# A change to a kernel

A Trainium2 kernel in Tile. Each change is traced through the code before it is run; then its result is given, and at the end why.

## The inputs

From the reference program:

~~~python
kernel_name = 'mk_gnn_resnorm_d2_gnn_256_fa9d8e'
~~~

The reference program's inputs, by name, type and shape:

~~~text
x: float32 [20000, 256]
src: int32 [340000]
dst: int32 [340000]
edge_type_8: int32 [340000]
L0_gnn_W1: float32 [8, 256, 256]
L0_gnn_self_w1: float32 [256, 256]
L0_gnn_b1: float32 [256]
L0_gnn_W2: float32 [8, 256, 256]
L0_gnn_self_w2: float32 [256, 256]
L0_gnn_b2: float32 [256]
L1_gnn_W: float32 [256, 256]
L1_gnn_a_l: float32 [1, 4, 64]
L1_gnn_a_r: float32 [1, 4, 64]
~~~

## The kernel

This version passes the check below. Parts that the changes do not touch are left out, as marked.

~~~python
from contextlib import ExitStack
import concourse.bass as bass
import concourse.tile as tile
from concourse import mybir
from concourse.bass import ds
from concourse.masks import make_identity
from concourse._compat import with_exitstack
F32 = mybir.dt.float32
BF16 = mybir.dt.bfloat16
I32 = mybir.dt.int32
I16 = mybir.dt.int16
FP16 = mybir.dt.float16
# ... lines 13 to 15 left out
DVE = mybir.EngineType.DVE
# ... lines 17 to 19 left out
P = 128
# ... lines 21 to 26 left out
T = 15
LEN = P + 5
DROP = LEN - P
ROWS = 8 * T
SLOTS = T * DROP
CH = T * LEN
T3 = 17
TH = (T + 1) // 2
BN = P // 2
HOME = BN - 3
CARRY = 12
AHEAD = 21
QS = 2
# ... lines 40 to 61 left out
):
    nc = tc.nc
    N, D = x.shape
# ... lines 65 to 70 left out
    last = N - (NB - 1) * P
# ... lines 72 to 74 left out
    TC = NT // P
# ... lines 76 to 80 left out
    NC = -(-COLS // T)
    RAW = min(30, NC // 2)
    CS = QS * LEN
# ... lines 84 to 86 left out
    assert tail > DROP * T and N * 512 < 2 ** 24
    SR = D + H
# ... lines 89 to 97 left out
    mid = T / 2
    lows = [max(0, int(HOME + slope * (t - mid) - 3.5 - 0.5 * vary * abs(t - mid) ** 0.5)) for t in range(T)]
    ends = [min(P, int(HOME + slope * (t + 1 - mid) + 5 + 0.5 * vary * abs(t + 1 - mid) ** 0.5)) for t in range(T)]
    HOME_LAST = int(HOME + slope * (tail / 2 / LEN - mid))
    lows[0], lows[T - 1], ends[T - 1] = 0, max(lows[T - 1], P - 21), P
    windows = list(zip(lows, ends))
    assert all(a <= b for (_, b), (a, _) in zip(windows, windows[1:]))
    halves = [(0, TH), (TH, T)]
# ... lines 106 to 149 left out
    def rows(i):
        return last if i == NB - 1 else P
    def tiles_of(b):
        return min(T3, -(-(last * T3 + BN) // P)) if b == NB - 1 else T3
    def load_weights(pool, w, own, bias):
        wt = pool.tile([P, 2, R + 1, D], F32, name="wt", bufs=1)
        for k in range(2):
            nc.scalar.dma_start(wt[:, k, :R, :], w[:, k * P:(k + 1) * P, :].rearrange("r p o -> p r o"))
            nc.scalar.dma_start(wt[:, k, R, :], own[k * P:(k + 1) * P, :])
# ... lines 159 to 189 left out
        rs = pool.tile([P, 1], F32, name="rs")
# ... lines 191 to 193 left out
    def load_types(pool, w, own):
        wt = pool.tile([P, 2, R + 1, D], F32, name="wt", bufs=1)
        for k in range(2):
            nc.scalar.dma_start(wt[:, k, :R, :], w[:, k * P:(k + 1) * P, :].rearrange("r p o -> p r o"))
            nc.scalar.dma_start(wt[:, k, R, :], own[k * P:(k + 1) * P, :])
# ... lines 199 to 230 left out
    def split_in(sp):
# ... lines 232 to 238 left out
        for i in range(NB + 1):
            if i + 2 < NB:
                vs[i + 2] = load(i + 2)
            if old:
                n, b, left, s = old
                nc.scalar.copy(s[:n, 1], left[:n])
# ... lines 245 to 248 left out
            if old:
                nc.vector.tensor_sub(s[:n, 2], left[:n], s[:n, 1])
                nc.sync.dma_start(xs[b * P:b * P + n], s[:n].rearrange("p k d -> p (k d)"))
                old = None
            if i < NB:
                left = sp.tile([P, D], F32, name="rest")
                nc.vector.tensor_sub(left[:m], v[:m], t[:m, 0])
                old = m, i, left, t
            yield
    def hr_parts(pool, row):
        n = row.shape[0]
        parts = row[:, SR + H:].bitcast(BF16).rearrange("p (k h) -> p k h", k=3)
        left = row[:, D:SR]
        for k in range(3):
            nc.vector.tensor_copy(parts[:, k], left)
            if k < 2:
                rest = pool.tile([n, H], F32, name=f"rest{k}")
                nc.vector.tensor_sub(rest, left, parts[:, k])
                left = rest
# ... lines 268 to 271 left out
        for of in (xs, h2s):
# ... lines 273 to 295 left out
    def load_ends(pool, keep):
        ends_of = [(pool if i else keep).tile([1, NC], I32, name=f"ends{i}") for i in range(3)]
        f = NC - 1
        for i, (c, z) in enumerate(((0, 0), (CH // 2, tail // 2), (CH - 1, tail - 1))):
# ... lines 300 to 303 left out
    def place_frames(ends_of, to):
        first, mid, end = ends_of
        nc.vector.memset(first[:, 0:1], 0)
# ... lines 307 to 311 left out
        nc.vector.tensor_tensor(to, mid, first, op=ALU.min)
# ... lines 313 to 315 left out
        return first
    def edges(k, keep, pools, ps, words):
# ... lines 318 to 327 left out
        def flat(of, q, n, none, e, after=0):
# ... lines 329 to 354 left out
        for name, of in zip(("hi", "lo"), words):
# ... lines 356 to 371 left out
        for t, (a, b) in enumerate(windows):
            nc.gpsimd.memset(edge[:, 0, t::T], float(a))
            nc.gpsimd.memset(edge[:, 1, t::T], float(R * (b - a)))
        pick = pool.tile([1, 15 * T], F32, name="pick")
        nc.gpsimd.memset(pick, 0.0)
        nc.gpsimd.memset(pick[:, 7 * T:8 * T], 1.0)
# ... lines 378 to 381 left out
        own = keep.tile([P, CS], BF16, name="ownloops")
        nc.vector.memset(own, 0.0)
# ... lines 384 to 386 left out
        for a in range(8):
            nc.tensor.matmul(pb[z, :NQ], pick[:, (7 - a) * T:(15 - a) * T], ff[:, a::8], start=(a == 0), stop=False)
# ... lines 389 to 407 left out
        for s, (q, n) in enumerate(slices):
# ... lines 409 to 425 left out
            at = pool.tile([P, QS, LEN], F32, name="at")[z, :n]
            nc.vector.scalar_tensor_tensor(at, fd, float(R), ft, op0=ALU.mult, op1=ALU.add)
            if s and tick():
                yield
            nc.vector.tensor_tensor(at, at, rat0[z, q:q + n].unsqueeze(2).to_broadcast([ROWS, n, LEN]), op=ALU.subtract)
# ... lines 431 to 434 left out
            same = pool.tile([P, QS, LEN], BF16, name="same")[z, :n]
# ... lines 436 to 445 left out
            by = pool.tile([P, QS, LEN], BF16, name="by")[z, :n]
# ... lines 447 to 451 left out
            nc.vector.tensor_scalar(v, at, 1.0, 0.0, op0=ALU.add, op1=ALU.max)
# ... lines 453 to 487 left out
            nc.vector.tensor_single_scalar(v, at, 1.0, op=ALU.add)
# ... lines 489 to 507 left out
            for x in range(2):
                over = pool.tile([P, QS, LEN], BF16, name="over")[z, :n]
                if x:
                    nc.vector.tensor_scalar(over, at, lims[z, 1:2], None, op0=ALU.is_ge)
                else:
                    nc.vector.tensor_single_scalar(over, at, 0.0, op=ALU.is_lt)
# ... lines 514 to 535 left out
            owns = own[z, :f].rearrange("p (q l) -> p q l", l=LEN)
# ... lines 537 to 566 left out
            out_ = pool.tile([P, QS, P], BF16, name="same")[z, :n]
# ... lines 568 to 631 left out
        for of, name in ((odd, "pr"), (own, "pl")):
            pt = ps.tile([P, 512], F32, name=name)
            for c in range(0, CS, 512):
                n = min(512, CS - c)
                nc.tensor.matmul(pt[0:1, :n], ones16, of[:, c:c + n], start=(c == 0), stop=(c + n == CS))
            sums.append(pt[0:1, :min(512, CS)])
        yield
        nc.vector.tensor_tensor(step[:, 1], firsts, k["bases"], op=ALU.subtract)
        nc.vector.tensor_single_scalar(step[:, 1], step[:, 1], float(CARRY - 1), op=ALU.is_gt)
        wide = pool.tile([1, 1], F32, name="wide")
        nc.vector.tensor_reduce(wide, step.rearrange("p a j -> p (a j)"), op=ALU.add, axis=AX.X)
        yield
        short = pool.tile([1, 1], F32, name="short")
        nc.vector.tensor_single_scalar(short, firsts[:, NC - 2:NC - 1], float(N - P), op=ALU.is_gt)
        nc.vector.tensor_add(wide, wide, short)
        wrongs = pool.tile([1, 1], F32, name="wrongs")
        nc.vector.tensor_reduce(wrongs, sums[0], op=ALU.add, axis=AX.X)
        yield
        many = pool.tile([1, 1], F32, name="many")
        nc.vector.tensor_reduce(many, sums[1], op=ALU.add, axis=AX.X)
        nc.vector.tensor_single_scalar(many, many, float(N), op=ALU.not_equal)
        nc.vector.tensor_add(wide, wide, wrongs)
        nc.vector.tensor_add(bad, wide, many)
        yield
    def node_of(bases, j, most=N - 1):
        return nc.values_load(bases[0:1, j:j + 1], engines=[SP], min_val=0, max_val=most,
                              skip_runtime_bounds_check_because=NODE)
    def by_chunks(table, ahead, k, pools, weights, load, use, side, pace, last, ranks, raw=0, parts=None):
        gp, sp, ps, pi, sums = pools
        wt, b3 = weights
        idx, code = k["idx"], k["code"]
        count = [T] * (NC - 1) + [COLS - (NC - 1) * T]
        tiles = [(j, t) for j in range(NC) for t in range(count[j])]
        got, loaded, hot, loop = {}, {}, {}, {}
        def gather(u):
            g, of = gp.tile([P, 3 * D], BF16, name="g"), table
            if tiles[u][0] < raw:
                g, of = g[:, :2 * D].bitcast(F32), x
            elif parts:
                for _ in parts:
                    pass
            got[u] = g
            nc.gpsimd.indirect_dma_start(
                out=g, out_offset=None, in_=of,
                in_offset=bass.IndirectOffsetOnAxis(ap=idx[:, u:u + 1], axis=0))
        def codes(c, n):
            return code[:, c:c + n]
        def compare_raw(j, q):
            h, f = q // 2, q * TH // 2
            m = min(TH // 2, T - f)
            w, c = R * widths[h], j * T + f
            s = sp.tile([P, TH, w], BF16, name=f"s{h}").rearrange("p t w -> p (t w)").bitcast(F32)
            s = hot[j, q] = s.rearrange("p (t w) -> p t w", w=w)
            nc.vector.tensor_tensor(s[:, :m], pi[:, 1:w + 1].unsqueeze(1).to_broadcast([P, m, w]),
                                    codes(c, m).unsqueeze(2).to_broadcast([P, m, w]), op=ALU.is_equal)
        def compare(j, h):
            f, e = halves[h]
            w, c = R * widths[h], j * T + f
            if j >= NC or f >= count[j]:
                return
            m = min(e, count[j]) - f
            s = hot[j, h] = sp.tile([P, TH, w], BF16, name=f"s{h}")
            nc.vector.tensor_tensor(s[:, :m], pi[:, 1:w + 1].unsqueeze(1).to_broadcast([P, m, w]),
                                    codes(c, m).unsqueeze(2).to_broadcast([P, m, w]), op=ALU.is_equal)
        def loop_marks(j):
            if j >= NC:
                return
            a = sp.tile([SLOTS, P], BF16, name="la")
            nc.vector.tensor_tensor(a, pi[:SLOTS, :P], k["node"][:, j:j + 1].to_broadcast([SLOTS, P]), op=ALU.is_equal)
            b = sp.tile([SLOTS, R], BF16, name="lb")
            nc.vector.tensor_tensor(b, pi[:SLOTS, :R], k["type"][:, j:j + 1].to_broadcast([SLOTS, R]), op=ALU.is_equal)
            loop[j] = a, b
        def loop_hots(j):
            if j >= NC:
                return
            a, b = loop.pop(j)
            x = WIDE + 1 + 3 * NK + j % 2 * R
            po = pi[:, x:x + R]
            nc.tensor.matmul(po, a, b, start=True, stop=True, skip_group_check=True)
            s = sp.tile([P, 2 * BN * R], BF16, name="lm", bufs=1)
            s = s.bitcast(F32) if raw and j < raw + 2 else s[:, :BN * R]
# ... lines 713 to 727 stand in the diff
            s = hot[j, t // n][:, t % n, :]
            for q in range(2):
                f, g = max(b, q * BN), min(e, (q + 1) * BN)
                if f < g:
                    yield q, f - q * BN, g - q * BN, s[:, R * (f - b):R * (g - b)]
        first_end = max(t for t in range(T) if windows[t][0] < BN)
        def evacuate(j, a, q, to):
            for h in range(2):
                o = to[:, h, :, q * BN:(q + 1) * BN]
                i = a[h, q].rearrange("p n r -> p r n")
                if h and q:
                    nc.vector.tensor_copy(o, i)
                else:
                    nc.scalar.copy(o, i)
        def make(j, to, rows_):
            pm = ps.tile([P, 512], F32, name="pm")
            for h in range(2):
                if rows_.dtype == F32:
                    nc.tensor.transpose(pm[:, D + h * P:D + (h + 1) * P], rows_[:, h * P:(h + 1) * P], ident)
                    continue
                for x in range(3):
                    nc.tensor.matmul(pm[:, D + h * P:D + (h + 1) * P], rows_[:, x * D + h * P:x * D + (h + 1) * P],
                                     identb, start=(x == 0), stop=(x == 2))
            ot = sp.tile([P, 2, P], F32, name="ot")
            nc.scalar.copy(ot.rearrange("p h n -> p (h n)"), pm[:, D:])
            yield
            yield
            yield
            p = pm[:, :D]
            for h in range(2):
                nc.tensor.matmul(p, ot[:, h, :], wt[:, h, R, :], start=(h == 0), stop=False)
            yield
            nc.tensor.matmul(p, ones3, b3, start=False, stop=False)
            for i in range(2 * R):
                nc.tensor.matmul(p, to[:, i % 2, i // 2, :P], wt[:, i % 2, i // 2, :], start=False,
                                 stop=(i == 2 * R - 1))
                if i % 2 and i < 2 * R - 1:
                    yield
            after = use(j, p, loaded.pop(j)[1])
            using.append([after, next(after)])
        making, using = [], []
        def make_on():
            if making and next(making[0], making) is making:
                making.pop(0)
        def use_on():
            if using and not (using[0][1] and ranks.pending):
                using[0][1] = next(using[0][0], using)
                if using[0][1] is using:
                    using.pop(0)
        for u in range(min(ahead, len(tiles))):
            gather(u)
        for j in range(min(2, NC)):
            loaded[j] = load(j)
        if raw:
            for q in range(4):
                compare_raw(0, q)
        else:
            compare(0, 0)
        while "ready" not in k:
            next(side)
        loop_marks(0)
        loop_hots(0)
        to = old = None
        a = {}
        for u, (j, t) in enumerate(tiles):
            n = count[j]
            if u + ahead < len(tiles):
                gather(u + ahead)
            if t == 0:
                a = {}
                old, to = to, sums[j % 2]
                if j + 2 < NC:
                    loaded[j + 2] = load(j + 2)
                if j >= raw:
                    compare(j, 1)
            if 0 < j < raw and t % (TH // 2) == 0 and t < T - TH // 2:
                compare_raw(j, t // (TH // 2) + 1)
            if t == T - TH // 2 and j + 1 < raw:
                compare_raw(j + 1, 0)
            if t == TH - 2:
# ... lines 808 to 827 stand in the diff
                    if j and q == 0:
                        at = nc.values_load(k["steps"][0:1, j - 1:j], engines=[DVE], min_val=0, max_val=P - 1,
                                            skip_runtime_bounds_check_because=NODE)
                        first = to[:, :, :, :CARRY].rearrange("p h r n -> p (h r) n")
                        nc.vector.tensor_add(first, first, old[:, :, :, ds(at, CARRY)].rearrange("p h r n -> p (h r) n"))
            make_on()
            if t == n - 1:
                making.append(make(j, to, loaded[j][0]))
            if pace(u) and not ranks.over:
                next(side, None)
            use_on()
        while making or using:
            make_on()
            if ranks.over or using and using[0][1] and ranks.pending:
                next(side, None)
            use_on()
        for _ in side if last else range(12):
            if not last:
                next(side, None)
    def rounds(words):
        with tc.tile_pool(name="pi", bufs=1, space=PSUM) as cps, tc.tile_pool(name="rows", bufs=1) as keep, \
                tc.tile_pool(name="rg", bufs=AHEAD + 1) as gp, \
                tc.tile_pool(name="rs", bufs=2) as sp, tc.tile_pool(name="rw", bufs=1) as wp, \
                tc.tile_pool(name="rp", bufs=1, space=PSUM) as ps, tc.manual_schedule():
            k = {}
            ranks = ordered(keep, k)
            parts = split_rows()
            first = heads(k, keep, wp, ps, words, parts)
            next(first)
            pi = cps.tile([P, WIDE + 1 + 3 * NK + 2 * R], F32, name="pi")
            coded = wp.tile([P, H, HF], F32, name="prod").rearrange("p h f -> p (h f)")[:, :3 * NK]
            nc.gpsimd.iota(coded.rearrange("p (k j) -> p k j", j=3), pattern=[[1, NK], [STEP, 3]], base=0,
                           channel_multiplier=0, allow_small_or_imprecise_dtypes=True)
            nc.vector.tensor_copy(pi[:, WIDE + 1:WIDE + 1 + 3 * NK], coded)
            nc.vector.tensor_copy(pi[:, :WIDE], wide_iota)
            nc.vector.memset(pi[:, WIDE:WIDE + 1], 0.0)
            sums = [wp.tile([P, 2, R, P + CARRY], F32, name=f"to{i}") for i in range(2)]
            for to in sums:
                nc.vector.memset(to[:, :, :, P:], 0.0)
            pools = gp, sp, ps, pi, sums
            side = order(ranks, ps, pi, words)
            round_one(k, pools, wp, first, parts, side, ranks)
            round_two(k, pools, wp, side, ranks)
    def heads(k, keep, wp, ps, words, parts):
        biases = [wp.tile([3, D], BF16, name=f"b3{i}") for i in range(2)]
        k["b3"] = biases
        pools = [None]
        rest = edges(k, keep, pools, ps, words)
        with tc.tile_pool(name="edges", bufs=1) as cp:
            pools[0] = cp
            next(rest)
            loaded = [wp.tile([3, D], F32, name=f"bt{i}") for i in range(2)]
            for bt, bias in zip(loaded, (b1, b2)):
                nc.scalar.dma_start(bt, bias.unsqueeze(0).to_broadcast([3, D]))
            while "ready" not in k:
                next(rest)
                yield
            for of, bt in zip(biases, loaded):
                yield from bias_parts(wp, of, bt)
            while next(rest) != "pause":
                yield
        with tc.tile_pool(name="fill", bufs=1) as fp:
            yield from fill_rows(fp)
        for i, _ in enumerate(parts):
            yield
            if i % 2:
                yield
        with tc.tile_pool(name="edges", bufs=1) as cp:
            pools[0] = cp
            yield from rest
        yield from ends_weights(k, wp)
    def order(ranks, ps, pi, words):
        with tc.tile_pool(name="rank", bufs=2) as op:
            yield from ranks.rank(op, ps, pi[:, WIDE:WIDE + 1])
        with tc.tile_pool(name="order", bufs=2) as op:
            yield from ranks.places(op, ps)
            yield from ranks.write(op, ps, pi)
        ranks.over = True
        yield
        with tc.tile_pool(name="unpack", bufs=2) as up:
            yield from ranks.unpack(up, ps, *words)
    def ends_weights(k, wp):
        wt = k["wgt"] = wp.tile([P, 2, SR + H], F32, name="wgt")
        nc.scalar.dma_start(wt[:, :, :D], wg.rearrange("(k p) o -> p k o", p=P))
        al = wp.tile([P, 2, H, HF], F32, name="al")
        nc.scalar.dma_start(al[:, 0], a_l.to_broadcast([P, H, HF]))
        nc.scalar.dma_start(al[:, 1], a_r.to_broadcast([P, H, HF]))
        yield
        yield
        yield
        for i in range(2):
            for s, c in ((1, D), (0, SR)):
                prod = wp.tile([P, H, HF], F32, name="prod")
                nc.vector.tensor_mul(prod, wt[:, i, :D].rearrange("p (h f) -> p h f", h=H), al[:, s])
                nc.vector.tensor_reduce(wt[:, i, c:c + H], prod, op=ALU.add, axis=AX.X)
                yield
    def load_rows(sp, table, at):
        r = sp.tile([P, 3 * D], BF16, name="own", bufs=4)
        nc.sync.dma_start(r, table[ds(at, P), :])
        return r
    def round_one(k, pools, wp, first, parts, side, ranks):
        _, sp, ps, _, _ = pools
        weights = load_types(wp, w1, self1), k["b3"][0]
        def load(j):
            if j < RAW + 2:
                r = sp.tile([P, 3 * D], BF16, name="own", bufs=4)[:, :2 * D].bitcast(F32)
                nc.sync.dma_start(r, x[ds(node_of(k["bases"], j, N - P), P), :])
                return r, None
            return load_rows(sp, xs, node_of(k["bases"], j)), None
        def steps():
            for _ in first:
                yield
            for _ in side:
                yield
        def use(j, p, _):
            h = sp.tile([P, 3, D], BF16, name="h3")
            nc.scalar.activation(h[:, 0, :], p, AF.Relu)
            left = sp.tile([P, D], F32, name="left")
            nc.vector.scalar_tensor_tensor(left, p, 0.0, h[:, 0, :], op0=ALU.max, op1=ALU.subtract)
            yield
            nc.scalar.copy(h[:, 1, :], left)
            yield
            nc.vector.tensor_sub(h[:, 2, :], left, h[:, 1, :])
            yield
            nc.sync.dma_start(h2s[ds(node_of(k["bases"], j), P), :], h.rearrange("p k d -> p (k d)"))
        by_chunks(xs, AHEAD, k, pools, weights, load, use, steps(),
                  lambda u: not ranks.begun or (u % 5 < 3 if ranks.placed else u % 4), False, ranks, RAW, parts)
    def round_two(k, pools, wp, side, ranks):
        _, sp, ps, _, _ = pools
        weights = load_types(wp, w2, self2), k["b3"][1]
        wt = k["wgt"]
        def load(j):
            at = node_of(k["bases"], j)
            y = sp.tile([P, D], F32, name="y", bufs=4)
            if j < NC - 1:
                nc.sync.dma_start(y, x[ds(node_of(k["bases"], j, N - P), P), :])
            else:
                nc.sync.dma_start(y, xp[ds(at, P), :])
            return load_rows(sp, h2s, at), y
        def use(j, p, y):
            nc.vector.tensor_add(y, y, p)
            st = sp.tile([P, 6], F32, name="st")
            nc.vector.bn_stats(st, y)
            mv = sp.tile([P, 2], F32, name="mv")
            nc.vector.bn_aggr(mv, st)
            yield
            rs = sp.tile([P, 2], F32, name="rs")
            nc.scalar.activation(rs[:, 0:1], mv[:, 1:2], AF.Sqrt, bias=eps)
            yield
            nc.vector.reciprocal(rs[:, 0:1], rs[:, 0:1])
            nc.vector.scalar_tensor_tensor(rs[:, 1:2], mv[:, 0:1], -1.0, rs[:, 0:1], op0=ALU.mult, op1=ALU.mult)
            yield
            x1 = sp.tile([P, D], F32, name="x1")
            nc.scalar.activation(x1, y, AF.Identity, bias=rs[:, 1:2], scale=rs[:, 0:1])
            yield
            yield
            yield
            yield True
            pt = ps.tile([P, 512], F32, name="pr")
            for i in range(2):
                nc.tensor.transpose(pt[:, i * P:(i + 1) * P], x1[:, i * P:(i + 1) * P], ident)
# ... lines 989 to 1000 left out
            at = node_of(k["bases"], j)
            nc.sync.dma_start(x1s[ds(at, P), :], x1)
            nc.sync.dma_start(table3s[ds(at + 1, P), :], row)
        by_chunks(h2s, AHEAD, k, pools, weights, load, use, side, lambda u: u % 5 < 3, True, ranks)
    class ordered:
        def __init__(self, keep, k):
            self.k = k
            self.pending = False
            self.over = self.begun = self.placed = False
# ... lines 1010 to 1015 left out
            self.at = keep.tile([P, -(-NB * (T3 + 1) // P)], I32, name="at")
# ... lines 1017 to 1046 left out
        def rank(self, sp, ps, zero):
            self.begun = True
# ... lines 1049 to 1058 left out
            def marks(b, total=None):
                mask = sp.tile([P, width], BF16, name="mask")
                for h, (c, e) in enumerate(halves):
# ... lines 1062 to 1087 left out
            all_ = sp.tile([P, 1], F32, name="all", bufs=1)
# ... lines 1089 to 1111 left out
            for b in range(NK):
                at, old = start[:, b:b + 1], None
                nxt = marks(b + 1) if b + 1 < NK else None
                coming = None
                for i, (c, n) in enumerate(cuts):
                    scan = ps.tile([P, 512], F32, name=("pl", "pr")[i % 2])[:, :n]
                    nc.vector.tensor_tensor_scan(scan, mask[:, c:c + n], zero.to_broadcast([P, n]), at,
                                                 op0=ALU.add, op1=ALU.add)
                    at = scan[:, n - 1:n]
# ... lines 1121 to 1154 left out
        def places(self, sp, ps):
# ... lines 1156 to 1210 left out
                some = sp.tile([P, T3 + 1], F32, name="some", bufs=1)
                nc.vector.tensor_scalar(some[:n], iota[:n, :T3 + 1], c[:n, G:], None, op0=ALU.is_le)
                of = sp.tile([P, T3 + 1], I32, name="of", bufs=1)
# ... lines 1214 to 1218 left out
            nc.sync.dma_start(self.at[:, :full], cols3[:full * P, :].rearrange("(l p) o -> p (l o)", p=P))
            if m > full * P:
                nc.vector.memset(self.at[:, full:], 0)
                nc.sync.dma_start(self.at[:m - full * P, full:], cols3[full * P:, :])
            yield
        def write(self, sp, ps, pi):
            k = self.k
            lots = self.lots
            held = sp.tile([P, NB], F32, name="held", bufs=1)
# ... lines 1228 to 1230 left out
            def begin(g):
# ... lines 1232 to 1235 left out
                begun = sp.tile([P, 2, NB], F32, name="begun")
                nc.scalar.copy(begun, x)
                mine = sp.tile([P, NB], F32, name="mine")
                nc.vector.tensor_scalar(mine, begun[:, 0, :], self.row, None, op0=ALU.is_le)
                group[g] = begun[:, 1, :], mine
# ... lines 1241 to 1256 left out
            def bring(m):
                g, _, n, first, last = lots[m]
                if first:
# ... lines 1260 to 1263 left out
                for x in range(n):
                    nc.tensor.matmul(pl[0].rearrange("p a b -> p (a b)"), a[:, x, :],
                                     ranked.pop((m, x)).rearrange("p a b -> p (a b)"),
                                     start=(first and x == 0), stop=(last and x == n - 1))
                made.pop(m)
                if last:
# ... lines 1270 to 1314 left out
            for m, (g, _, _, first, _) in enumerate(lots):
                more = m + 1 < len(lots)
                if first:
# ... lines 1318 to 1334 left out
        def unpack(self, sp, ps, to3, own3):
# ... lines 1336 to 1338 left out
            for i in range(len(lots)):
                r = sp.tile([P, P], I32, name="t", bufs=len(lots))
                nc.gpsimd.indirect_dma_start(
                    out=r, out_offset=None, in_=recs3,
                    in_offset=bass.IndirectOffsetOnAxis(ap=self.at[:, i:i + 1], axis=0))
# ... lines 1344 to 1347 left out
            for r, (b, m) in zip(rs, lots):
# ... lines 1349 to 1352 left out
                own = sp.tile([P, P], BF16, name="uo")
                nc.scalar.copy(own[:m], bits[:m])
                nc.sync.dma_start(ownd[b:b + m, :], own[:m])
# ... lines 1356 to 1365 left out
    def split(pool, v, shape, name):
        parts = pool.tile([P, *shape[:-1], 3, shape[-1]], BF16, name=name)
        left = v
        at = (slice(None),) * len(shape)
        for k in range(3):
            nc.vector.tensor_copy(parts[(*at, k)], left)
            if k < 2:
                rest = pool.tile([P, *shape], F32, name=f"{name}{k}")
                nc.vector.tensor_sub(rest, left, parts[(*at, k)])
                left = rest
        return parts
    def attention(words):
        with tc.tile_pool(name="ac", bufs=1) as cp, tc.tile_pool(name="ag", bufs=4) as gp, \
# ... lines 1379 to 1393 left out
            LN = 4
# ... lines 1395 to 1398 left out
            def load_ob(b, q):
# ... lines 1400 to 1406 left out
                at = b * (T3 + 1) + 4 * q
                nc.sync.dma_start(obs[b][:, 4 * q:4 * q + n].rearrange("p t q -> p (t q)"),
                                  ownd[at:at + n, :].rearrange("t q -> (t q)").unsqueeze(0).to_broadcast([P, n * P]))
# ... lines 1410 to 1526 left out
            def measure(k):
# ... lines 1528 to 1530 left out
                at = k["b"] % LN
                if at == 0:
                    norms.append((sp.tile([P, LN, 2], F32, name="mv"), []))
                nc.vector.bn_aggr(norms[-1][0][:, at, :], st)
                norms[-1][1].append((k["b"], o))
            def write(k):
# ... lines 1537 to 1540 left out
                rs = sp.tile([P, LN, 2], F32, name="rs")
# ... lines 1542 to 1544 left out
                for i, (b, o) in enumerate(done):
# ... lines 1546 to 1549 left out
            def step(i):
                a, b, c = (blocks.get(x) for x in (i, i - 1, i - 2))
# ... lines 1552 to 1642 left out
    def general_path(keep):
        def sort(k, pool, psum, key, other, typ):
# ... lines 1645 to 1667 left out
            before = psum.tile([EP, NB], F32, name="before")
# ... lines 1669 to 1674 left out
            first = pool.tile([P, NB], F32, name="first")
            nc.vector.tensor_tensor_scan(first, ntf, zeros[:, :NB], 0.0, op0=ALU.add, op1=ALU.add)
            nc.vector.tensor_sub(first, first, ntf)
            base = pool.tile([EP, NB], F32, name="base")
            nc.vector.scalar_tensor_tensor(base, first[:EP], float(P), before, op0=ALU.mult, op1=ALU.add)
# ... lines 1680 to 1683 left out
            begun = pool.tile([P, TC], F32, name="begun")
            le = pool.tile([P, NB], F32, name="le")
            for j in range(TC):
                nc.vector.tensor_scalar(le, first, tid[:, j:j + 1], None, op0=ALU.is_le, op1=ALU.add,
                                        accum_out=begun[:, j:j + 1])
            bid = pool.tile([P, TC], I32, name="bid")
            nc.vector.tensor_scalar(bid, begun, -1.0, None, op0=ALU.add)
# ... lines 1691 to 1698 left out
            slot = pool.tile([EP, F], I32, name="slot", bufs=2)
# ... lines 1700 to 1704 left out
        def scatter(k, slot, recs):
            group = f"rec{k}"
            for j in range(slot.shape[1]):
# ... lines 1708 to 1710 left out
                tc.declare_no_dep(st.ins, group=group, reason="each edge has a slot of its own")
# ... lines 1712 to 1756 left out
        def relational(k, table, agg):
            U = 4
            with tc.tile_pool(name="loop", bufs=2) as lp, tc.tile_pool(name="loop_ps", bufs=4, space=PSUM) as lps, \
# ... lines 1760 to 1780 left out
                    slot = tp.tile([EP, n], I32, name="slot")
# ... lines 1782 to 1825 left out
        with tc.tile_pool(name="acc", bufs=1) as ap:
# ... lines 1827 to 1831 left out
            with tc.tile_pool(name="loop", bufs=2) as lp, tc.tile_pool(name="loop_ps", bufs=2, space=PSUM) as lps, \
                    tc.tile_pool(name="loop_io", bufs=1) as io:
                def compute(loc, blocks, g):
                    s = one_hot(lp, loc, U)
                    pst = lps.tile([P, U, P], F32, name="pst")
                    for u in range(U):
                        nc.tensor.transpose(pst[:, u, :], s[:, u, :], ident)
                    st = lp.tile([P, U, P], F32, name="st")
                    nc.scalar.copy(st, pst)
                    pen = lp.tile([P, U, P], F32, name="pen")
                    nc.scalar.activation(pen, pst, AF.Copy, bias=-BIG, scale=BIG)
                    top = lp.tile([P, U, H], F32, name="top")
                    for u in range(U):
                        pr = lps.tile([P, H, P], F32, name="pr")
                        for h in range(H):
                            nc.tensor.transpose(pr[:, h, :], g[:, u, GW + h:GW + h + 1].to_broadcast([P, P]), ident)
                        own = lp.tile([P, H, P], F32, name="own")
                        nc.vector.tensor_add(own, pr, pen[:, u, :].unsqueeze(1).to_broadcast([P, H, P]))
                        nc.vector.tensor_reduce(top[:, u, :], own, op=ALU.max, axis=AX.X)
                    now = lp.tile([P, U, 2 * H], F32, name="now")
                    down = lp.tile([P, U, H], F32, name="down")
                    pe = lps.tile([P, U, 2 * H], F32, name="pe")
                    at = [hs[:, ds(b, 1), :].rearrange("p o d -> p (o d)") for b in blocks]
                    a = lp.tile([P, U, H], F32, name="a")
                    for u in range(U):
                        nc.vector.tensor_copy(a[:, u, :], at[u][:, :H])
                    nc.vector.tensor_add(a, a, top)
                    nc.vector.scalar_tensor_tensor(lift[:, :, H:], a, SLOPE, a, op0=ALU.mult, op1=ALU.max)
                    for u in range(U):
                        nc.vector.tensor_max(now[:, u, :], at[u], lift[:, u, :])
                        nc.vector.tensor_sub(down[:, u, :], at[u][:, H:], now[:, u, H:])
                        nc.vector.tensor_copy(at[u][:, H:], now[:, u, H:])
                        nc.tensor.matmul(pe[:, u, :], st[:, u, :], now[:, u, :], start=True, stop=True)
                    nc.scalar.activation(down, down, AF.Exp)
                    e = lp.tile([P, U, H], F32, name="e")
                    nc.vector.tensor_add(e, pe[:, :, :H], g[:, :, GW:])
                    nc.vector.scalar_tensor_tensor(e, e, SLOPE, e, op0=ALU.mult, op1=ALU.max)
                    nc.vector.tensor_sub(e, e, pe[:, :, H:])
                    nc.scalar.activation(e, e, AF.Exp)
                    m = lp.tile([P, U, H, GH], F32, name="m")
                    nc.vector.tensor_mul(m, g[:, :, :GW].rearrange("p u (h f) -> p u h f", h=H),
                                         e.unsqueeze(3).to_broadcast([P, U, H, GH]))
                    for u in range(U):
                        po = lps.tile([P, H, GH], F32, name="po")
                        nc.tensor.matmul(po, s[:, u, :], m[:, u], start=True, stop=True)
                        to = acc[:, ds(blocks[u], 1), :].rearrange("p o (h f) -> p (o h) f", h=H)
                        nc.vector.tensor_mul(to, to, down[:, u, :].unsqueeze(2).to_broadcast([P, H, GH]))
                        nc.vector.tensor_add(to, to, po)
                edge_loop(1, table3, GR, U, 8, 2, io, compute)
            with tc.tile_pool(name="end", bufs=3) as ep:
                for i in range(NB):
                    n = rows(i)
                    y = ep.tile([P, D], F32, name="y")
                    nc.sync.dma_start(y, x1d[i * P:(i + 1) * P, :])
                    heads = acc[:, i, :].rearrange("p (h f) -> p h f", h=H)
                    den = ep.tile([P, H], F32, name="den")
                    nc.vector.tensor_scalar_max(den, heads[:, :, HF], 1e-30)
                    nc.vector.reciprocal(den, den)
                    o = ep.tile([P, H, HF], F32, name="o")
                    nc.vector.tensor_mul(o, heads[:, :, :HF], den.unsqueeze(2).to_broadcast([P, H, HF]))
                    of = o.rearrange("p h f -> p (h f)")
                    nc.vector.tensor_add(of, of, y)
                    layer_norm(ep, of, y)
                    nc.scalar.dma_start(out[i * P:i * P + n, :], y[:n])
    with tc.tile_pool(name="words", bufs=1) as both:
        words = [both.tile([P, WORDS], I32, name=f"words{i}") for i in range(2)]
        rounds(words)
        attention(words)
    with tc.If(flag_of(bad, "flag2") != 0):
        first_products()
        with tc.tile_pool(name="keep", bufs=1) as keep:
            general_path(keep)
_INS = ["x", "src", "dst", "edge_type_8", "L0_gnn_W1", "L0_gnn_self_w1", "L0_gnn_b1", "L0_gnn_W2",
        "L0_gnn_self_w2", "L0_gnn_b2", "L1_gnn_W", "L1_gnn_a_l", "L1_gnn_a_r"]
def kernel(**inputs):
    import numpy as np
    import concourse.bacc as bacc
    from concourse.bass_utils import run_bass_kernel_spmd
    nc = bacc.Bacc("TRN2", target_bir_lowering=False, num_devices=1)
    arrays, args = {}, []
    for name in _INS:
        a = np.ascontiguousarray(inputs[name])
        arrays[f"in_{name}"] = a
        args.append(nc.dram_tensor(f"in_{name}", a.shape, mybir.dt.from_np(a.dtype), kind="ExternalInput").ap())
    out = nc.dram_tensor("out_0", arrays["in_x"].shape, F32, kind="ExternalOutput").ap()
    with tile.TileContext(nc) as tc:
        gnn_kernel(tc, *args, out)
    return run_bass_kernel_spmd(nc, [arrays], core_ids=[0]).results[0]["out_0"]
~~~

## The check

Each version is built for the chip and then run in the instruction-level simulator with its race detector on. The run must end, and the outputs must be finite and agree with the reference within bounds. A version can fail by a data race, a semaphore race, a deadlock, NaN or inf, wrong values, a read of memory that it has not written, or a refusal by the build. The simulator fills memory that was never written with NaN and refuses most reads of bytes that still belong to an earlier tile. Tile gives a tile its slot at its first write; tiles of one tag take their slots in the order in which the code first writes them, while other ready work may be reordered; a deadlock over slots is found when the kernel is built. The race detector takes semaphore waits and drains, with what follows from them, as order. Queue order serves between TensorE's matmuls and transposes, except in the row-tile case below; on another engine it does not order a compute instruction's write after an earlier compute instruction's read, whatever the distance. It also counts as data races, when nothing orders them, two engines on one PSUM bank and 32-partition quadrant, reads included; two matmuls from different row tiles of one tiling mode into one bank and quadrant; and two Pool instructions in which different Q7 cores both read or both write the same 16 partitions, the cores being counted from each operand's start partition. A wait on an engine's compute instruction covers its earlier compute instructions. Most reads of SBUF or PSUM bytes last written under another tensor's name are refused, padding included.

## Change 1, to the kernel above

~~~diff
--- before.py
+++ after.py
@@ -713,15 +713,16 @@
             loop[j] = s
             nc.vector.tensor_tensor(s.rearrange("p (n r) -> p n r", r=R), k["half"].unsqueeze(2).to_broadcast([P, BN, R]),
                                     po.unsqueeze(1).to_broadcast([P, BN, R]), op=ALU.mult)
-        def loop_sums(j, q):
+        def loop_sums(j, h, q):
             own, s = loaded[j][0], loop[j]
             x = slice(q * BN, (q + 1) * BN)
             n_parts = 1 if own.dtype == F32 else 3
-            for h in range(2):
+            begun = (h, q) in a
+            if not begun:
                 a[h, q] = ps.tile([P, BN, R], F32, name=f"a{h}{q}")
-                for v in range(n_parts):
-                    nc.tensor.matmul(a[h, q].rearrange("p n r -> p (n r)"), own[x, v * D + h * P:v * D + (h + 1) * P],
-                                     s[x], start=(v == 0), stop=(v == n_parts - 1), skip_group_check=True)
+            for v in range(n_parts):
+                nc.tensor.matmul(a[h, q].rearrange("p n r -> p (n r)"), own[x, v * D + h * P:v * D + (h + 1) * P],
+                                 s[x], start=(v == 0 and not begun), stop=(v == n_parts - 1), skip_group_check=True)
         def spans(j, t):
             b, e = windows[t]
             n = TH // 2 if j < raw else TH
@@ -808,20 +809,22 @@
                 loop_marks(j + 1)
             if t == TH and j + 1 >= raw:
                 compare(j + 1, 0)
-            if t == TH + 1:
+            for i, at in enumerate((2, 3, T - 3, T - 2) if n == T else range(1, 5)):
+                if t == at:
+                    loop_sums(j, i % 2, i // 2)
+            if t == T - 1:
                 loop_hots(j + 1)
-            if t in (0, 3):
-                loop_sums(j, t // 3)
             g = got.pop(u)
             n_parts = 1 if j < raw else 3
             for h in range(2):
                 for v in range(n_parts):
                     for q, b, e, s in spans(j, t):
-                        if (h, q) not in a:
+                        first = (h, q) not in a
+                        if first:
                             a[h, q] = ps.tile([P, BN, R], F32, name=f"a{h}{q}")
                         nc.tensor.matmul(a[h, q][:, b:e, :].rearrange("p n r -> p (n r)"),
                                          g[:, v * D + h * P:v * D + (h + 1) * P], s,
-                                         start=False, stop=(v == n_parts - 1), skip_group_check=True)
+                                         start=first, stop=(v == n_parts - 1), skip_group_check=True)
             for q in range(2):
                 if t == (n - 1 if q or n <= first_end else first_end):
                     evacuate(j, a, q, to)
~~~

### Trace

1. The hunks, in diff order.
 - `loop_sums(j, h, q)`: one half per call. It touches the PSUM tags `a00`..`a11`, with `start` set only if `(h, q)` is not yet in `a`.
 - Main loop, schedule: the four calls go to t = 2, 3, 12, 13 for a full chunk and to t = 1..4 for a short one. `loop_hots(j + 1)` goes from t = 9 to t = 14, touching tag `lm` (bufs=1) and a slice of `pi`.
 - Gather matmuls: `start=first`, true on the first matmul into each `a[h, q]`.

2. Which call covers what? `i % 2` is h and `i // 2` is q, so a full chunk has t=2 (0,0), t=3 (1,0), t=12 (0,1), t=13 (1,1). Each pair occurs exactly once. Before, each q call did both h values. The same four sums are issued.

3. Does a sum fall before its evacuation? q=1 is evacuated at `n - 1` = 14, after 12 and 13. q=0 goes at `first_end`, the last t with `windows[t][0] < BN`. The low edge is about 61 + slope·(t − 7.5) − 3.5 less a spread, so it is still under 64 for t up to 7 with any non-negative slope. `first_end` is at least 7, past 2 and 3. The sums also stand above `evacuate` in the body.

4. The accumulation, chunk 0. At t=0, `windows[0]` starts at 0, so the first matmul is h=0, v=0, q=0: `first` is true, the tile is made, and `start=True` writes columns b:e only. The output spans all 128 partitions, so the bank's bits are cleared in all four quadrants and set on those columns. With three parts, v=1 finds `(0, 0)` in `a`, so `first` is False and it adds. That is right, since `first` is evaluated per matmul.

5. t=1 writes a shifted, overlapping window with `start=False`. The Trainium skill's PSUM page states that such a matmul adds where the bit is set and overwrites where it is clear. Shared columns add, and new columns are overwritten despite whatever the previous chunk left there. No stale sum survives.

6. At t=2 `loop_sums(0, 0, 0)` has `begun` True, so `start` is False. It writes the whole `[P, BN, R]` tile: window columns add and the rest are overwritten. From then on every column has its bit set and every later matmul adds. For q=1 the first window reaching past column 64 starts the bank; t=12 and 13 fill in the remaining columns. Before evacuation the whole tile has been written, so `scalar.copy` or `tensor_copy` meets no unwritten NaN.

7. Could a second `start=True` clear a partial sum? Only `(h, q) not in a` gives one, and `a = {}` is reset only at t=0. The closure `a` is by_chunks' variable; `loop_sums` assigns an item only, so it sees the reset dictionary. Four tiles have four tags and two live PSUM tiles share no bank, so groups do not clear each other. The evacuated slot of the earlier chunk is reused at the new tile's first write, which waits for the release. `a01` is evacuated at t=14 and rewritten in the next chunk.

8. Row tiles. `own[x, ...]` with 64 rows sits at partition 0 or 64, while the gather matmuls contract all 128. Does an ordering problem arise now that a 128-row matmul precedes a 64-row one? In one bank `a[h, q]` only one 64-row position ever appears, since q fixes `x`. The race rule names different row tiles of one tiling mode; 128-row and 64-row matmuls are different modes. The order 64 then 128 was already there with no engine wait between, and the new 128-then-64 pair is the same pair reversed. MATMULs also start and complete in program order, as the skill's TensorE page states. No two differing 64-row tiles meet in one bank.

9. `lm`, bufs=1. `loop_hots(j + 1)` writes the slot after the readers of chunk j's `s`. The last reader is now `loop_sums(j, 1, 1)` at t=13, and `loop_hots` stands at t=14. Left at t=9 it would have taken the slot while sums at 12 and 13 were still to be issued; moved, it asks for the slot after them. The DVE product waits for the t=13 matmul, which waits on nothing later. No cycle.

10. `la` and `lb`: `loop_marks(j + 1)` at t = TH − 2 = 6, popped at 14. One pair is live and there are two slots. `loop[j]` and `loop[j + 1]` are separate keys. The next sum needs `s` at t=2 of the following chunk, or at t=1 if that one is short, after the t=14 write in both cases. The `po` slice alternates with `j % 2`, and its matmul has its own start.

11. `own`, bufs=4. `loaded[j]` must live to t=13. `loaded.pop(j)` is inside `make(j)`, appended only at t = n − 1 after the sums, and `make` reads the same rows anyway. Lifetime is unchanged. Loads for j+1 and j+2 plus chunk j − 1's tail fit four slots as before.

12. Types. For j below raw the gathers and `own` are F32 against F32 `s`; for raw and raw+1, `own` and `lm` are F32 while gathers are bf16. Each matmul has matching operands and the output is F32 in every case, so opening with one dtype and adding with another is legal.

13. Short last chunk. `range(1, 5)` covers all four pairs if n is at least 5; the old code needed n at least 4. If windows never reached q=1, `begun` is False and the first part starts the bank itself. If n is at or below `first_end`, both q go out at n − 1, with sums issued earlier in that body. COLS is in left-out lines, so n is not fixed on the page. `loop_hots(NC)` would return at once, so missing t=14 there is harmless.

14. New names. `at` is rebound by the enumerate each trip and by `values_load` right before its use; `first` is recomputed per matmul and later rebound for the carry add. Neither is read across. No closure in by_chunks uses them.

15. Weighing. The riskiest access is the full-bank `loop_sums` matmul on a partly written bank. `start=first` on the bank's opener closes it, because it clears the bits over all partitions. The one-slot `lm` is closed by the move to T − 1. What remains is the unseen n of the last chunk and the treatment of an interleaved group, where `skip_group_check=True` is set. The forecast is a pass, with sums differing only in rounding order.

Verdict before the run: it passes the check (chance of passing: 87 in 100).

### Result

The version passed the check. It also gave the right result on a Trainium2 chip.

## Why change 1 passed

A near version deadlocked:

~~~text
DeadlockException: Deadlock detected!
Tile lm_622 (needed by I-623, InstTensorTensor from kernel.py::714) is waiting for a slot of tag 'lm' (without tag= or offset=, a tile's tag is its name) of pool 'rs' (bufs=1); all of that tag's slots are held by lm_489.
Tile g_663 (needed by I-666, InstDMACopy from kernel.py::674) is waiting for a slot of tag 'g' (without tag= or offset=, a tile's tag is its name) of pool 'rg' (bufs=22); all of that tag's slots are held by g_376, g_380, g_384, g_388, g_392, g_396, g_400, g_404, g_408, g_491, g_511, g_521, g_535, g_544, g_556, g_569, g_582, g_599, g_617, g_629, g_640, g_654.
[cut]
~~~

From that version to this one:

~~~diff
--- before.py
+++ after.py
@@ -792,5 +792,4 @@
         a = {}
         for u, (j, t) in enumerate(tiles):
-            globals()['cur']=(u,last)
             n = count[j]
             if u + ahead < len(tiles):
@@ -811,9 +810,9 @@
             if t == TH and j + 1 >= raw:
                 compare(j + 1, 0)
-            if t == TH + 1:
-                loop_hots(j + 1)
-            for i, at in enumerate((1, 2, T - 3, T - 2) if n == T else range(1, 5)):
+            for i, at in enumerate((2, 3, T - 3, T - 2) if n == T else range(1, 5)):
                 if t == at:
                     loop_sums(j, i % 2, i // 2)
+            if t == T - 1:
+                loop_hots(j + 1)
             g = got.pop(u)
             n_parts = 1 if j < raw else 3
@@ -841,5 +840,4 @@
                 next(side, None)
             use_on()
-        print("AT END", flush=True)
         while making or using:
             make_on()
@@ -847,10 +845,7 @@
                 next(side, None)
             use_on()
-        left = 0
         for _ in side if last else range(12):
-            left += 1
             if not last:
                 next(side, None)
-        print("LEFT", last, left, flush=True)
     def rounds(words):
         with tc.tile_pool(name="pi", bufs=1, space=PSUM) as cps, tc.tile_pool(name="rows", bufs=1) as keep, \
@@ -912,5 +907,4 @@
             yield from ranks.write(op, ps, pi)
         ranks.over = True
-        print('OVER', globals().get('cur'), flush=True)
         yield
         with tc.tile_pool(name="unpack", bufs=2) as up:
@@ -1927,3 +1921,2 @@
         gnn_kernel(tc, *args, out)
     return run_bass_kernel_spmd(nc, [arrays], core_ids=[0]).results[0]["out_0"]
-import concourse.bacc as bacc
~~~

The fragile place is tag `lm`, declared with `bufs=1`. Its two last readers, the q=1 sums, now stand at t=12 and t=13. `if t == T - 1:` puts `loop_hots(j + 1)` at t=14, after both, so the next product asks for the slot only once every reader has been issued.

The near version kept `if t == TH + 1:`, that is t=9. It also had the q=0 sums at t=1 and t=2 and some debug lines; those sums stand before t=9 as well, so they are not the readers in question. Its message has `lm_622` waiting for `lm_489`. The held `g` tiles fit chunk 0: nine evenly spaced ids (likely u=12 to 20) and thirteen later ones (u=21 to 33), with `g_663` as u=34, requested at t=13. So TensorE likely stopped at t=12, where the first late sum reads `lm_489`. Likely some TensorE work before that sum needed VectorE work behind I-623; the message, cut short, does not name that link. The one-slot rule comes from the code and the message.

The accumulation holds too. In a full chunk `start=first` opens each bank, and the PSUM page says later matmuls add where the bit is set and overwrite where it is clear. `start=(v == 0 and not begun)` keeps a sum from clearing a bank already open.

The trace in hindsight. The forecast was right. Step 9 decided it: it placed the last `lm` readers at t=13 and the next product at t=14, and named t=9 as the bad place, which the near version's deadlock bears out. Its wording that the product at t=9 "would have taken the slot" is inexact: the message shows `lm_622` waiting for the slot that `lm_489` holds. Steps 4 to 7 close the accumulation risk. Step 13 rested on the left-out `COLS`, so whether the short chunk has n of at least 5 was open; the pass settles it for this input. The treatment of the interleaved groups, left open in step 15, is settled by the pass, and the correct chip result supports the bit handling on trn2.

To carry over. When readers of a one-slot tile move later in a loop, check that the next tile's first write still stands after the last of them in code order. When another matmul becomes the opener of a PSUM bank, check that exactly one `start` falls in each group.
